# A change to a kernel

A Trainium2 kernel in raw Bass. Each change is traced through the code before it is run; then its result is given, and at the end why.

## The inputs

From the reference program:

~~~python
kernel_name = 'mk_adaln_ffn_d1_seqx_r8_ca1eb2'
~~~

The reference program's inputs, by name, type and shape:

~~~text
x: float32 [64, 32, 512]
cond_128: float32 [64, 128]
L0_cond_W0: float32 [128, 128]
L0_cond_b0: float32 [128]
L0_cond_W1: float32 [128, 128]
L0_cond_b1: float32 [128]
L0_cond_W2: float32 [128, 8]
L0_cond_b2: float32 [8]
L0_cond_weight: float32 [8, 32, 32, 1]
L0_cond_bias_k: float32 [8, 32]
L0_ffn_w_gate: float32 [256, 512]
L0_ffn_s_wgate: float32 [256]
L0_ffn_w_up: float32 [256, 512]
L0_ffn_s_wup: float32 [256]
L0_ffn_w_down: float32 [512, 256]
L0_ffn_s_wdown: float32 [512]
L0_ffn_inv_gate: float32 [512]
L0_ffn_inv_up: float32 [512]
L0_ffn_inv_inter: float32 [256]
~~~

## The kernel

This version passes the check below.

~~~python
from contextlib import ExitStack
import concourse.bass as bass
from concourse import mybir
ALU = mybir.AluOpType
ACT = mybir.ActivationFunctionType
AX_X = mybir.AxisListType.X
F32 = mybir.dt.float32
BF16 = mybir.dt.bfloat16
FP16 = mybir.dt.float16
U16 = mybir.dt.uint16
I32 = mybir.dt.int32
FP16_ONE = 0x3C00
BF16_ONE = 0x3F80
P = 128
QMAX = 127.0
SCALE_FLOOR = 1e-08
SWIGLU_LIMIT = 10.0
HALF_OFFSET = 1536.0
ROUND_MAGIC = 1.5 * 2.0**23 + float(0x6600)
LAG = dict(mix=-1, y=-1, xs=0, amax=2, scale=2, quant=2, turn=3, qT=3, gate_up=3, gate=4, silu=4, siluw=4, up=4,
           inter=4, xi=4, amax_i=5, scale_i=5, quant_i=5, turn_i=6, qiT=6, down=6, res=6)
SCALE_I_SLOT = LAG["scale_i"] - LAG["scale"]
def cond_columns(HID, B, K):
    at, where = 0, {}
    for name, n in (("emb", B), ("w0", HID), ("w1", HID), ("w2", K), ("b0", 1), ("b1", 1)):
        where[name] = (at, at + n)
        at += n
    return where, at
def top_half(ap):
    return ap.bitcast(BF16).rearrange("p (n two) -> p n two", two=2)[:, :, 1]
def low_fp16(ap):
    return ap.bitcast(FP16).rearrange("p (n two) -> p n two", two=2)[:, :, 0]
def adaln_ffn_kernel(nc: bass.Bass, x, cond_pack, b2, mix_stack, ident, w_gate_up, w_down, rows, out):
    ROWS, H = x.shape
    B, K = b2.shape
    C = ROWS // B
    G = P // C
    T = ROWS // P
    I = w_down.shape[0]
    HC, IC = H // P, I // P
    HID = P
    cols, cond_width = cond_columns(HID, B, K)
    WARM_COLUMNS = 512
    WGU_LOADS = 2
    PARTS = 3
    QUAD = 32
    STACK = PARTS * QUAD
    MIX_WIDTH = C * C + C
    MIX_CUTS = (0, MIX_WIDTH // 2, MIX_WIDTH)
    SLOTS = T + SCALE_I_SLOT
    DRAIN = T - 1 + LAG["quant"] + 1
    LAST = T - 1
    AHEAD = LAG["gate_up"]
    UP_HALVES = 2
    TWO_READERS = (0, LAST)
    FIRST_HALVES = (slice(0, H // 2), slice(H // 2, H))
    XS_BUFS, Y_BUFS, RES_BUFS, XI_BUFS = 4, 4, 4, 3
    x_tiles = x.rearrange("(t p) h -> t p h", p=P)
    out_tiles = out.rearrange("(t p) h -> t p h", p=P)
    with ExitStack() as ctx:
        def sb(name, shape, dt=F32):
            return ctx.enter_context(nc.sbuf_tensor(name, shape, dt))
        def sem(name):
            return ctx.enter_context(nc.semaphore(name))
        cond = sb("cond", [P, cond_width])
        b2_sb = sb("b2_sb", [B, K])
        mix = sb("mix", [STACK, MIX_WIDTH])
        eyes = sb("eyes", [P, 2 * P], U16)
        eye16 = eyes[:, 0:P].bitcast(FP16)
        eye_bf = eyes[0:B, P:P + B].bitcast(BF16)
        wgu = sb("wgu", [P, PARTS, HC, 2 * I])
        wd = sb("wd", [P, PARTS, IC, H])
        row_sb = sb("row_sb", list(rows.shape))
        swd = row_sb[:, 0:H]
        inv_gu = row_sb[:, H:3 * H].rearrange("p (n h) -> p n h", n=2)
        swg, swu, inv_i = (row_sb[:, 3 * H + n * I:3 * H + (n + 1) * I] for n in range(3))
        ones = sb("ones", [P, 1])
        h1 = sb("h1", [HID, B])
        h2 = sb("h2", [HID, B])
        logits = sb("logits", [B, K])
        neg_max = sb("neg_max", [B, 1])
        exps = sb("exps", [B, K])
        exp_sum = sb("exp_sum", [B, 1])
        exp_rsum = sb("exp_rsum", [B, 1])
        att = sb("att", [B, QUAD // K, K])
        attT = sb("attT", [STACK, G, QUAD], BF16)
        blocks = sb("blocks", [P, C + 1, QUAD])
        low_sum = sb("low_sum", [P, WGU_LOADS])
        split_flag = sb("split_flag", [1, 1], I32)
        low_out = sb("low_out", [P, HC * 2 * I // WGU_LOADS], BF16)
        warm = sb("warm", [1, 3])
        warm_in = sb("warm_in", [P, WARM_COLUMNS], BF16)
        x_sb = sb("x_sb", [P, T, H])
        y = sb("y", [P, Y_BUFS, H], BF16)
        xs = sb("xs", [P, XS_BUFS, 2, H])
        qT = sb("qT", [P, 2, 2 * HC, P], BF16)
        glu = sb("glu", [P, 2, I])
        inter = sb("inter", [P, 2, I], BF16)
        xi = sb("xi", [P, XI_BUFS, I])
        qiT = sb("qiT", [P, 2, IC, P], BF16)
        res = sb("res", [P, RES_BUFS, H])
        last_up = sb("last_up", [P, I])
        amax = sb("amax", [P, SLOTS, 3])
        scales = sb("scales", [P, SLOTS, 3, 4])
        rscales = sb("rscales", [P, SLOTS, 3, 4])
        def gu_scale(of, c, half):
            return of[:, c, 0, half:half + 1]
        def inter_scale(of, c):
            return of[:, c + SCALE_I_SLOT, 1, 0:1]
        bank = ctx.enter_context(nc.psum_tensor("bank", [P, 8, 512], F32))
        mix_ps = [bank[:, 0, :], bank[:, 1, :]]
        tr_ps = [bank[:, 2 + b, :].bitcast(FP16) for b in range(2)]
        gu_ps = [bank[:, 4, :], bank[:, 5, :]]
        up_ps = [bank[:, 4 + b, 0:I] for b in range(2)]
        tri_ps = bank[:, 6, :].bitcast(FP16)
        down_ps = bank[:, 7, :]
        first_ps = [bank[:, 2 * n, half] for n, half in enumerate(FIRST_HALVES)]
        agg_ps = [bank[:, 4, :], bank[:, 5, :], bank[:, 6, 0:C]]
        h_ps = [bank[:, 0, 0:B], bank[:, 1, 0:B]]
        logit_ps = bank[0:B, 2, 0:K]
        attT_ps = bank[0:STACK, 1, 128:128 + B // 2].bitcast(BF16)
        flag_ps = bank[0:1, 7, 0:1]
        warm_ps = bank[:, 3, :]
        cond_in = sem("cond_in")
        b2_in = sem("b2_in")
        mix_in = sem("mix_in")
        eye_in = sem("eye_in")
        wgu_in = [sem("wgu_first_in"), sem("wgu_second_in")]
        wd_in = sem("wd_in")
        swd_in = sem("swd_in")
        inv_in = sem("inv_in")
        glu_rows_in = sem("glu_rows_in")
        x_in = [sem(f"x_in_{t}") for t in range(T)]
        h_mm = sem("h_mm")
        h_act = sem("h_act")
        logit_mm = sem("logit_mm")
        softmax_step = sem("softmax_step")
        exp_done = sem("exp_done")
        mix_step = sem("mix_step")
        part_done = sem("part_done")
        attT_mm = sem("attT_mm")
        attT_done = sem("attT_done")
        agg_mm = sem("agg_mm")
        blocks_done = sem("blocks_done")
        attT_zeroed = sem("attT_zeroed")
        first_mixed = sem("first_mixed")
        first_y = sem("first_y")
        second_amax = sem("second_amax")
        gate_turned = sem("gate_turned")
        ones_done = sem("ones_done")
        att_zeroed = sem("att_zeroed")
        warm_set = sem("warm_set")
        amax_set = sem("amax_set")
        low_done = sem("low_done")
        flag_mm = sem("flag_mm")
        flag_done = sem("flag_done")
        wgu_split = sem("wgu_split")
        wd_scaled = sem("wd_scaled")
        wd_split_pool = sem("wd_split_pool")
        wd_split_dve = sem("wd_split_dve")
        out_stored = [sem(f"out_stored_{b}") for b in range(RES_BUFS)]
        mix_done = sem("mix_done")
        y_done = sem("y_done")
        xs_done = sem("xs_done")
        xs_gate_done = sem("xs_gate_done")
        xs_up_done = sem("xs_up_done")
        qT_up_done = sem("qT_up_done")
        amax_up_done = sem("amax_up_done")
        amax_done = sem("amax_done")
        scale_done = sem("scale_done")
        rscale_done = sem("rscale_done")
        qg_done = sem("qg_done")
        qu_done = sem("qu_done")
        tr_done = sem("tr_done")
        qT_done = sem("qT_done")
        gu_done = sem("gu_done")
        gate_done = sem("gate_done")
        silu_done = sem("silu_done")
        siluw_done = sem("siluw_done")
        up_done = sem("up_done")
        inter_done = sem("inter_done")
        xi_done = sem("xi_done")
        amax_i_done = sem("amax_i_done")
        qi_done = sem("qi_done")
        tri_done = sem("tri_done")
        qiT_done = sem("qiT_done")
        down_done = sem("down_done")
        res_done = sem("res_done")
        last_up_done = sem("last_up_done")
        last_product_done = sem("last_product_done")
        last_xi_done = sem("last_xi_done")
        last_down_done = sem("last_down_done")
        last_res_done = sem("last_res_done")
        last_stored = sem("last_stored")
        def wait_tile(eng, s, c):
            if c >= 0:
                eng.wait_ge(s, c + 1)
        def has(s, stage):
            return 0 <= s - LAG[stage] < T
        def rscales_ready(eng, slot):
            eng.wait_ge(rscale_done, slot + 1)
        def wgu_rows(n):
            return slice(n * HC // WGU_LOADS, (n + 1) * HC // WGU_LOADS)
        def turned(c, half):
            return tr_ps[(c + half) % 2 if c in TWO_READERS else c % 2][:, half * H:(half + 1) * H]
        LAST_HALVES = (slice(0, H // 2), slice(H // 2, H))
        def down_bank(c):
            return {LAST - 2: bank[:, 0, :], LAST - 1: bank[:, 1, :]}.get(c, down_ps)
        last_down_ps = [bank[:, 3, :], down_ps]
        def turned_inter(c):
            return (tr_ps[0] if c in (LAST - 2, LAST) else tri_ps)[:, 0:I]
        def less_top_half(rest, whole):
            return nc.vector.scalar_tensor_tensor(out=rest, in0=whole, scalar=1.0, in1=top_half(whole), op0=ALU.mult, op1=ALU.subtract)
        def weigh(product, value, weights):
            return nc.vector.scalar_tensor_tensor(out=product, in0=value, scalar=1.0, in1=weights, op0=ALU.mult, op1=ALU.mult)
        def split_wd(eng, part, i):
            whole = wd[:, part - 1, i, :]
            if eng is nc.vector:
                return less_top_half(wd[:, part, i, :], whole)
            return eng.tensor_tensor(wd[:, part, i, :], whole, top_half(whole), ALU.subtract)
        def bias_of(c):
            return blocks[:, C, c:c + 1]
        def low_halves(n):
            flat = wgu[:, 0, wgu_rows(n)].rearrange("p c n -> p (c n)").bitcast(U16)
            return flat.rearrange("p (n two) -> p n two", two=2)[:, :, 0]
        block = ctx.enter_context(nc.Block())
        @block.sync
        def _(sp):
            def load_x(t):
                sp.dma_start(x_sb[:, t, :], x_tiles[t]).then_inc(x_in[t], 16)
            def load_wgu(n):
                sp.dma_start(wgu[:, 0, wgu_rows(n)],
                             w_gate_up.rearrange("(c p) n -> p c n", p=P)[:, wgu_rows(n)]).then_inc(wgu_in[n], 16)
            sp.dma_start(cond[:], cond_pack).then_inc(cond_in, 16)
            sp.dma_start(wd[:, 0], w_down.rearrange("(c p) n -> p c n", p=P)).then_inc(wd_in, 16)
            sp.dma_start(row_sb[:, 0:H], rows[:, 0:H]).then_inc(swd_in, 16)
            load_wgu(0)
            load_x(0)
            load_wgu(1)
            sp.dma_start(row_sb[:, H:3 * H], rows[:, H:3 * H]).then_inc(inv_in, 16)
            load_x(1)
            load_x(2)
            load_x(3)
            sp.dma_start(row_sb[:, 3 * H:], rows[:, 3 * H:]).then_inc(glu_rows_in, 16)
            for t in range(4, T):
                load_x(t)
            for c in range(T - 1):
                wait_tile(sp, res_done, c)
                sp.dma_start(out_tiles[c], res[:, c % RES_BUFS, :]).then_inc(out_stored[c % RES_BUFS], 16)
            for n, half in enumerate(LAST_HALVES):
                sp.wait_ge(last_res_done, n + 1)
                sp.dma_start(out_tiles[T - 1][:, half], res[:, (T - 1) % RES_BUFS, half]).then_inc(last_stored, 16)
            for b in range(RES_BUFS):
                sp.wait_ge(out_stored[b], 16 * len(range(b, T - 1, RES_BUFS)))
            sp.wait_ge(last_stored, 16 * len(LAST_HALVES))
        @block.gpsimd
        def _(pool):
            nc.gpsimd.memset(ones[:], 1.0).then_inc(ones_done, 1)
            nc.gpsimd.memset(att[:], 0.0).then_inc(att_zeroed, 1)
            nc.gpsimd.memset(amax[:], 1.0).then_inc(amax_set, 1)
            nc.gpsimd.memset(attT[:], 0.0).then_inc(attT_zeroed, 1)
            pool.wait_ge(wd_in, 16)
            pool.wait_ge(swd_in, 16)
            pool.wait_ge(mix_step, 4)
            for i in range(IC):
                nc.gpsimd.tensor_tensor(wd[:, 0, i, :], wd[:, 0, i, :], swd, ALU.mult).then_inc(wd_scaled, 1)
            pool.wait_ge(inv_in, 16)
            def split_wd_again(i):
                pool.wait_ge(wd_split_dve, i + 1)
                split_wd(nc.gpsimd, 2, i).then_inc(wd_split_pool, 1)
            def split_wgu():
                pool.wait_ge(flag_done, 1)
                flag = pool.value_load(split_flag[0:1, 0:1], min_val=0, max_val=2**31 - 1)
                with pool.If(flag != 0):
                    for part in range(1, PARTS):
                        if part > 1:
                            pool.wait_ge(wgu_split, part - 1)
                        whole, rest = (wgu[:, n].rearrange("p c n -> p (c n)") for n in (part - 1, part))
                        nc.gpsimd.tensor_tensor(rest, whole, top_half(whole), ALU.subtract).then_inc(wgu_split, 1)
                pool.end_ifs()
            def weigh_silu(c):
                wait_tile(pool, silu_done, c)
                nc.gpsimd.tensor_tensor(glu[:, c % 2, :], glu[:, c % 2, :], swu, ALU.mult).then_inc(siluw_done, 1)
            def smooth_inter(c):
                wait_tile(pool, inter_done, c)
                wait_tile(pool, tri_done, c - XI_BUFS)
                nc.gpsimd.tensor_tensor(xi[:, c % XI_BUFS, :], inter[:, c % 2, :], inv_i, ALU.mult).then_inc(xi_done, 1)
            def weigh_half(c, half):
                return nc.gpsimd.tensor_tensor(xs[:, c % XS_BUFS, half], y[:, c % Y_BUFS, :], inv_gu[:, half], ALU.mult)
            wait_tile(pool, y_done, 0)
            cut = FIRST_HALVES[1]
            nc.gpsimd.tensor_tensor(xs[:, 0, 0, cut], y[:, 0, cut], inv_gu[:, 0, cut], ALU.mult).then_inc(xs_done, 1)
            for s in range(1, DRAIN):
                if has(s, "siluw"):
                    if s == LAG["siluw"]:
                        pool.wait_ge(glu_rows_in, 16)
                    weigh_silu(s - LAG["siluw"])
                if has(s, "xs"):
                    c = s - LAG["xs"]
                    wait_tile(pool, y_done, c)
                    wait_tile(pool, tr_done, c - XS_BUFS)
                    weigh_half(c, 0).then_inc(xs_gate_done, 1)
                if has(s, "xi"):
                    smooth_inter(s - LAG["xi"])
                if has(s, "xs"):
                    weigh_half(s - LAG["xs"], 1).then_inc(xs_done, 1)
                if s in (1, 2):
                    split_wd_again(s - 1)
                if s == 2:
                    split_wgu()
            weigh_silu(LAST - 1)
            smooth_inter(LAST - 1)
        @block.scalar
        def _(act):
            act.dma_start(mix[:], mix_stack).then_inc(mix_in, 16)
            act.dma_start(b2_sb[:], b2).then_inc(b2_in, 16)
            act.dma_start(eyes[:], ident).then_inc(eye_in, 16)
            act.wait_ge(ones_done, 1)
            nc.scalar.activation(warm[:, 0:1], ones[0:1, :], ACT.Gelu)
            for n, (h, bias) in enumerate(((h1, "b0"), (h2, "b1"))):
                act.wait_ge(h_mm, n + 1)
                nc.scalar.activation(h[:], h_ps[n], ACT.Gelu, bias=cond[:, cols[bias][0]:cols[bias][1]]).then_inc(h_act, 1)
            nc.scalar.activation(warm[:, 1:2], ones[0:1, :], ACT.Exp)
            act.wait_ge(softmax_step, 2)
            nc.scalar.activation(exps[:], logits[:], ACT.Exp, bias=neg_max[:], accum_out=exp_sum[:]).then_inc(exp_done, 1)
            nc.scalar.activation(warm[:, 2:3], ones[0:1, :], ACT.Silu)
            def sum_low_halves(n):
                act.wait_ge(wgu_in[n], 16)
                if n:
                    act.wait_ge(low_done, n)
                nc.scalar.activation(low_out[:], low_halves(n), ACT.Copy, accum_out=low_sum[:, n:n + 1]).then_inc(low_done, 1)
            def evict_y(c):
                wait_tile(act, mix_done, c)
                wait_tile(act, xs_done, c - Y_BUFS)
                wait_tile(act, xs_gate_done, c - Y_BUFS - 1)
                if c == Y_BUFS:
                    act.wait_ge(xs_up_done, 3)
                nc.scalar.activation(y[:, c % Y_BUFS, :], mix_ps[c % 2], ACT.Identity, bias=bias_of(c)).then_inc(y_done, 1)
            def quantise(c, half, done):
                nc.scalar.activation(xs[:, c % XS_BUFS, half, :], xs[:, c % XS_BUFS, half, :], ACT.Copy, bias=ROUND_MAGIC,
                                     scale=gu_scale(rscales, c, half)).then_inc(done, 1)
            for n in range(WGU_LOADS):
                sum_low_halves(n)
            act.wait_ge(blocks_done, 3)
            act.wait_ge(first_mixed, 1)
            nc.scalar.activation(y[:, 0, FIRST_HALVES[0]], first_ps[0], ACT.Identity, bias=bias_of(0)).then_inc(first_y, 1)
            wait_tile(act, mix_done, 0)
            nc.scalar.activation(y[:, 0, FIRST_HALVES[1]], first_ps[1], ACT.Identity, bias=bias_of(0)).then_inc(y_done, 1)
            evict_y(1)
            act.wait_ge(flag_mm, 1)
            nc.scalar.copy(split_flag[:].bitcast(F32), flag_ps).then_inc(flag_done, 1)
            evict_y(2)
            rscales_ready(act, 0)
            quantise(0, 0, qg_done)
            quantise(0, 1, qu_done)
            evict_y(3)
            def silu(c):
                wait_tile(act, gate_done, c)
                nc.scalar.activation(glu[:, c % 2, :], glu[:, c % 2, :], ACT.Silu).then_inc(silu_done, 1)
            def evict_qiT(c):
                wait_tile(act, tri_done, c)
                wait_tile(act, down_done, c - 2)
                nc.scalar.activation(qiT[:, c % 2].rearrange("p c n -> p (c n)"), turned_inter(c), ACT.Copy,
                                     bias=-HALF_OFFSET).then_inc(qiT_done, 1)
            def quantise_inter(c):
                rscales_ready(act, c + SCALE_I_SLOT)
                nc.scalar.activation(xi[:, c % XI_BUFS, :], xi[:, c % XI_BUFS, :], ACT.Copy, bias=ROUND_MAGIC,
                                     scale=inter_scale(rscales, c)).then_inc(qi_done, 1)
            for s in range(3, DRAIN):
                if has(s, "silu"):
                    silu(s - LAG["silu"])
                if has(s, "qiT"):
                    evict_qiT(s - LAG["qiT"])
                if has(s, "qT") and s > LAG["qT"]:
                    c = s - LAG["qT"]
                    wait_tile(act, tr_done, c)
                    wait_tile(act, gu_done, c - 2)
                    nc.scalar.activation(qT[:, c % 2].rearrange("p c n -> p (c n)"), tr_ps[c % 2], ACT.Copy,
                                         bias=-HALF_OFFSET).then_inc(qT_done, 1)
                if s == AHEAD + 1:
                    evict_y(s)
                elif has(s, "y") and s > AHEAD:
                    evict_y(s - LAG["y"])
                if has(s, "quant"):
                    c = s - LAG["quant"]
                    rscales_ready(act, c)
                    quantise(c, 0, qg_done)
                    quantise(c, 1, qu_done)
                if s == AHEAD + 1:
                    evict_y(s - LAG["y"])
                if has(s, "quant_i"):
                    quantise_inter(s - LAG["quant_i"])
            wait_tile(act, tr_done, LAST)
            wait_tile(act, gu_done, LAST - 2)
            nc.scalar.activation(qT[:, LAST % 2, 0:HC].rearrange("p c n -> p (c n)"), turned(LAST, 0), ACT.Copy,
                                 bias=-HALF_OFFSET).then_inc(qT_done, 1)
            silu(LAST - 1)
            evict_qiT(LAST - 3)
            quantise_inter(LAST - 2)
            evict_qiT(LAST - 2)
            silu(LAST)
            quantise_inter(LAST - 1)
            evict_qiT(LAST - 1)
            quantise_inter(LAST)
            evict_qiT(LAST)
        @block.vector
        def _(dve):
            def scale_slot(slot):
                if slot < T:
                    wait_tile(dve, amax_done, slot)
                if 0 <= slot - SCALE_I_SLOT < T:
                    wait_tile(dve, amax_i_done, slot - SCALE_I_SLOT)
                nc.vector.tensor_scalar(scales[:, slot, :, 0:2], amax[:, slot, :].unsqueeze(1).broadcast_to((P, 2, 3)),
                                        1.0 / QMAX, SCALE_FLOOR, ALU.mult, ALU.max).then_inc(scale_done, 1)
                dve.wait_ge(scale_done, slot + 1)
                nc.vector.reciprocal(rscales[:, slot, :, 0:2], scales[:, slot, :, 0:2]).then_inc(rscale_done, 1)
            def gate(c):
                wait_tile(dve, gu_done, c)
                nc.vector.scalar_tensor_tensor(out=glu[:, c % 2, :], in0=gu_ps[c % 2][:, 0:I], scalar=gu_scale(scales, c, 0),
                                               in1=swg, op0=ALU.mult, op1=ALU.mult).then_inc(gate_done, 1)
            def amax_inter(c, xi_ready):
                wait_tile(dve, xi_ready, c)
                nc.vector.tensor_reduce(amax[:, c + SCALE_I_SLOT, 2:3], xi[:, c % XI_BUFS, :], AX_X, ALU.max,
                                        apply_absolute_value=True).then_inc(amax_i_done, 1)
            def up(c):
                wait_tile(dve, siluw_done, c)
                nc.vector.scalar_tensor_tensor(out=up_ps[c % 2], in0=gu_ps[c % 2][:, I:2 * I], scalar=gu_scale(scales, c, 1),
                                               in1=glu[:, c % 2, :], op0=ALU.mult, op1=ALU.mult).then_inc(up_done, 1)
            def clip(c):
                wait_tile(dve, xi_done, c - 2)
                nc.vector.tensor_scalar(inter[:, c % 2, :], up_ps[c % 2], SWIGLU_LIMIT, -SWIGLU_LIMIT,
                                        ALU.min, ALU.max).then_inc(inter_done, 1)
            def add_x(c):
                wait_tile(dve, down_done, c)
                if c >= RES_BUFS:
                    dve.wait_ge(out_stored[c % RES_BUFS], 16 * (c // RES_BUFS))
                nc.vector.scalar_tensor_tensor(out=res[:, c % RES_BUFS, :], in0=down_bank(c), scalar=inter_scale(scales, c),
                                               in1=x_sb[:, c, :], op0=ALU.mult, op1=ALU.add).then_inc(res_done, 1)
            columns = warm_in[:].rearrange("p (n two) -> p n two", two=2)
            for n, value in enumerate((1.3671875, -0.7265625)):
                nc.vector.memset(columns[:, :, n], value).then_inc(warm_set, 1)
            def split_mix(rows, part):
                cut = mix[rows, MIX_CUTS[part]:MIX_CUTS[part + 1]]
                nc.vector.tensor_tensor(cut, cut, top_half(cut), ALU.subtract).then_inc(mix_step, 1)
            once, twice = slice(0, 2 * QUAD), slice(0, QUAD)
            dve.wait_ge(mix_in, 16)
            split_mix(once, 0)
            split_mix(once, 1)
            dve.wait_ge(logit_mm, 1)
            dve.wait_ge(b2_in, 16)
            nc.vector.tensor_tensor(logits[:], logit_ps, b2_sb[:], ALU.add).then_inc(softmax_step, 1)
            dve.wait_ge(softmax_step, 1)
            nc.vector.tensor_reduce(neg_max[:], logits[:], AX_X, ALU.max, negate=True).then_inc(softmax_step, 1)
            dve.wait_ge(mix_step, 1)
            split_mix(twice, 0)
            dve.wait_ge(exp_done, 1)
            dve.wait_ge(att_zeroed, 1)
            nc.vector.reciprocal(exp_rsum[:], exp_sum[:]).then_inc(softmax_step, 1)
            dve.wait_ge(softmax_step, 3)
            nc.vector.tensor_scalar(att[:, 0, :], exps[:], exp_rsum[:], None, ALU.mult).then_inc(part_done, 1)
            for part in range(1, PARTS):
                dve.wait_ge(part_done, part)
                less_top_half(att[:, part, :], att[:, part - 1, :]).then_inc(part_done, 1)
            dve.wait_ge(mix_step, 2)
            split_mix(twice, 1)
            dve.wait_ge(attT_mm, 1)
            dve.wait_ge(attT_zeroed, 1)
            nc.vector.tensor_copy(attT[:, :, 0:T], attT_ps.rearrange("p (t s) -> p s t", s=G)).then_inc(attT_done, 1)
            for n, outputs in enumerate((slice(0, C // 2), slice(C // 2, C), slice(C, C + 1))):
                dve.wait_ge(agg_mm, n + 1)
                nc.vector.transpose(blocks[:, outputs, :].rearrange("p o t -> p (o t)"), agg_ps[n]).then_inc(blocks_done, 1)
            dve.wait_ge(wd_scaled, IC)
            for i in range(IC):
                split_wd(nc.vector, 1, i).then_inc(wd_split_dve, 1)
            dve.wait_ge(inv_in, 16)
            dve.wait_ge(first_y, 1)
            for half in (1, 0):
                cut = FIRST_HALVES[0]
                weigh(xs[:, 0, half, cut], y[:, 0, cut], inv_gu[:, half, cut]).then_inc(xs_up_done, 1)
            wait_tile(dve, y_done, 0)
            cut = FIRST_HALVES[1]
            weigh(xs[:, 0, 1, cut], y[:, 0, cut], inv_gu[:, 1, cut]).then_inc(xs_up_done, 1)
            dve.wait_ge(amax_set, 1)
            dve.wait_ge(xs_up_done, 3)
            nc.vector.tensor_reduce(amax[:, 0, 1:2], xs[:, 0, 1, :], AX_X, ALU.max,
                                    apply_absolute_value=True).then_inc(amax_up_done, 1)
            wait_tile(dve, xs_done, 0)
            nc.vector.tensor_reduce(amax[:, 0, 0:1], xs[:, 0, 0, :], AX_X, ALU.max,
                                    apply_absolute_value=True).then_inc(amax_done, 1)
            dve.wait_ge(amax_up_done, 1)
            scale_slot(0)
            dve.wait_ge(xs_gate_done, 1)
            nc.vector.tensor_reduce(amax[:, 1, 0:1], xs[:, 1, 0, :], AX_X, ALU.max,
                                    apply_absolute_value=True).then_inc(second_amax, 1)
            wait_tile(dve, xs_done, 1)
            nc.vector.tensor_reduce(amax[:, 1, 1:2], xs[:, 1, 1, :], AX_X, ALU.max,
                                    apply_absolute_value=True).then_inc(amax_done, 1)
            dve.wait_ge(gate_turned, 1)
            nc.vector.tensor_scalar(qT[:, 0, 0:HC].rearrange("p c n -> p (c n)"), turned(0, 0), -HALF_OFFSET, None,
                                    ALU.add).then_inc(qT_done, 1)
            wait_tile(dve, tr_done, 0)
            nc.vector.tensor_scalar(qT[:, 0, HC:2 * HC].rearrange("p c n -> p (c n)"), turned(0, 1), -HALF_OFFSET, None,
                                    ALU.add).then_inc(qT_up_done, 1)
            dve.wait_ge(second_amax, 1)
            scale_slot(1)
            for s in range(LAG["gate"], DRAIN):
                if has(s, "gate"):
                    if s == LAG["gate"]:
                        dve.wait_ge(glu_rows_in, 16)
                    gate(s - LAG["gate"])
                if has(s, "amax"):
                    c = s - LAG["amax"]
                    wait_tile(dve, xs_done, c)
                    wait_tile(dve, xs_gate_done, c - 1)
                    nc.vector.tensor_reduce(amax[:, c, 0:2], xs[:, c % XS_BUFS], AX_X, ALU.max,
                                            apply_absolute_value=True).then_inc(amax_done, 1)
                if has(s, "amax_i"):
                    amax_inter(s - LAG["amax_i"], xi_done)
                scale_slot(s - LAG["scale"])
                if has(s, "up"):
                    up(s - LAG["up"])
                if has(s, "inter"):
                    wait_tile(dve, up_done, s - LAG["inter"])
                    clip(s - LAG["inter"])
                if has(s, "res"):
                    add_x(s - LAG["res"])
            gate(LAST - 1)
            wait_tile(dve, tr_done, LAST)
            nc.vector.tensor_scalar(qT[:, LAST % 2, HC:2 * HC].rearrange("p c n -> p (c n)"), turned(LAST, 1), -HALF_OFFSET, None,
                                    ALU.add).then_inc(qT_up_done, 1)
            amax_inter(LAST - 2, xi_done)
            scale_slot(LAST - 2 + SCALE_I_SLOT)
            up(LAST - 1)
            wait_tile(dve, up_done, LAST - 1)
            clip(LAST - 1)
            gate(LAST)
            nc.vector.scalar_tensor_tensor(out=last_up[:], in0=gu_ps[LAST % 2][:, I:2 * I], scalar=gu_scale(scales, LAST, 1),
                                           in1=swu, op0=ALU.mult, op1=ALU.mult).then_inc(last_up_done, 1)
            amax_inter(LAST - 1, xi_done)
            scale_slot(LAST - 1 + SCALE_I_SLOT)
            dve.wait_ge(last_up_done, 1)
            wait_tile(dve, silu_done, LAST)
            nc.vector.tensor_tensor(up_ps[LAST % 2], last_up[:], glu[:, LAST % 2, :], ALU.mult).then_inc(last_product_done, 1)
            dve.wait_ge(last_product_done, 1)
            clip(LAST)
            wait_tile(dve, inter_done, LAST)
            wait_tile(dve, tri_done, LAST - XI_BUFS)
            nc.vector.tensor_tensor(xi[:, LAST % XI_BUFS, :], inter[:, LAST % 2, :], inv_i, ALU.mult).then_inc(last_xi_done, LAST + 1)
            amax_inter(LAST, last_xi_done)
            scale_slot(LAST + SCALE_I_SLOT)
            for c in range(LAST - 3, LAST):
                add_x(c)
            b = (T - 1) % RES_BUFS
            dve.wait_ge(out_stored[b], 16 * ((T - 1) // RES_BUFS))
            for n, half in enumerate(LAST_HALVES):
                dve.wait_ge(last_down_done, n + 1)
                nc.vector.scalar_tensor_tensor(out=res[:, b, half], in0=last_down_ps[n][:, half], scalar=inter_scale(scales, T - 1),
                                               in1=x_sb[:, T - 1, half], op0=ALU.mult, op1=ALU.add).then_inc(last_res_done, 1)
        @block.tensor
        def _(pe):
            def part(name):
                return cond[:, cols[name][0]:cols[name][1]]
            def keep_warm(times, columns=WARM_COLUMNS, into=warm_ps):
                for _ in range(times):
                    nc.tensor.matmul(into[:, 0:columns], warm_in[:, 0:P], warm_in[:, 0:columns], start=True, stop=True)
            pe.wait_ge(warm_set, 2)
            keep_warm(4)
            pe.wait_ge(cond_in, 16)
            nc.tensor.matmul(h_ps[0], part("w0"), part("emb"), start=True, stop=True).then_inc(h_mm, 1)
            keep_warm(1, WARM_COLUMNS // 2)
            pe.wait_ge(h_act, 1)
            nc.tensor.matmul(h_ps[1], part("w1"), h1[:], start=True, stop=True).then_inc(h_mm, 1)
            keep_warm(1, WARM_COLUMNS // 2)
            pe.wait_ge(h_act, 2)
            nc.tensor.matmul(logit_ps, h2[:], part("w2"), start=True, stop=True).then_inc(logit_mm, 1)
            keep_warm(3)
            pe.wait_ge(exp_done, 1)
            keep_warm(1)
            pe.wait_ge(part_done, 1)
            keep_warm(1, WARM_COLUMNS // 2)
            pe.wait_ge(part_done, PARTS)
            pe.wait_ge(eye_in, 16)
            for n in range(PARTS):
                last = nc.tensor.transpose(attT_ps[n * QUAD:(n + 1) * QUAD, :], top_half(att[:].rearrange("b a k -> b (a k)")), eye_bf)
            last.then_inc(attT_mm, 1)
            keep_warm(1, WARM_COLUMNS // 2)
            pe.wait_ge(attT_done, 1)
            for n, product in enumerate(agg_ps):
                pe.wait_ge(mix_step, (PARTS, 4, 4)[n])
                at = n * (C // 2) * C
                nc.tensor.matmul(product, attT[:].rearrange("p s t -> p (s t)"), top_half(mix[:, at:at + product.shape[-1]]),
                                 start=True, stop=True).then_inc(agg_mm, 1)
            keep_warm(2, WARM_COLUMNS // 2)
            def mix_tile(c):
                if c == 0:
                    pe.wait_ge(blocks_done, 2)
                pe.wait_ge(x_in[c], 16)
                wait_tile(pe, y_done, c - 2)
                pieces = list(zip(first_ps, FIRST_HALVES, (first_mixed, mix_done))) if c == 0 else [(mix_ps[c % 2], slice(0, H), mix_done)]
                for mixed, cut, done in pieces:
                    for b in range(G):
                        quarter = slice(b * C, (b + 1) * C)
                        last = nc.tensor.matmul(mixed[quarter, :], blocks[quarter, 0:C, c], x_sb[quarter, c, cut],
                                                start=True, stop=True)
                    last.then_inc(done, 1)
            def turn_tile(c):
                wait_tile(pe, qT_done, c - 2)
                if c == 1:
                    pe.wait_ge(qT_up_done, 1)
                if c == LAST:
                    wait_tile(pe, qT_done, c - 1)
                for half, done in enumerate((qg_done, qu_done)):
                    wait_tile(pe, done, c)
                    rounded = low_fp16(xs[:, c % XS_BUFS, half, :])
                    for h in range(HC):
                        last = nc.tensor.transpose(turned(c, half)[:, h * P:(h + 1) * P], rounded[:, h * P:(h + 1) * P], eye16)
                    if c == 0 and half == 0:
                        last.then_inc(gate_turned, 1)
                last.then_inc(tr_done, 1)
            def turn_inter(c):
                wait_tile(pe, qi_done, c)
                wait_tile(pe, qiT_done, c - (1 if c < LAST - 2 else 2))
                rounded = low_fp16(xi[:, c % XI_BUFS, :])
                for i in range(IC):
                    last = nc.tensor.transpose(turned_inter(c)[:, i * P:(i + 1) * P], rounded[:, i * P:(i + 1) * P], eye16)
                last.then_inc(tri_done, 1)
            def down(c, between=None):
                wait_tile(pe, qiT_done, c)
                if c == 0:
                    pe.wait_ge(wd_split_pool, IC)
                    pe.wait_ge(wd_split_dve, IC)
                if c < LAST - 2:
                    wait_tile(pe, res_done, c - 1)
                else:
                    wait_tile(pe, y_done, LAST)
                    wait_tile(pe, qT_done, LAST)
                    pe.wait_ge(qT_up_done, UP_HALVES)
                for n in range(PARTS):
                    for i in range(IC):
                        if between and (n, i) == (PARTS - 1, IC - 1):
                            between()
                        last = nc.tensor.matmul(down_bank(c), qiT[:, c % 2, i, :], top_half(wd[:, n, i]),
                                                start=(n == 0 and i == 0), stop=(n == PARTS - 1 and i == IC - 1))
                last.then_inc(down_done, 1)
            def gate_up(c, parts):
                b = c % 2
                if c == 0:
                    for n in range(WGU_LOADS):
                        pe.wait_ge(wgu_in[n], 16)
                    if parts > 1:
                        pe.wait_ge(wgu_split, PARTS - 1)
                wait_tile(pe, qT_done, c)
                wait_tile(pe, inter_done, c - 2)
                for half in range(2):
                    if half == 1 and c in TWO_READERS:
                        pe.wait_ge(qT_up_done, UP_HALVES if c == LAST else 1)
                    for n in range(parts):
                        for h in range(HC):
                            last = nc.tensor.matmul(gu_ps[b][:, half * I:(half + 1) * I], qT[:, b, half * HC + h, :],
                                                    top_half(wgu[:, n, h])[:, half * I:(half + 1) * I],
                                                    start=(n == 0 and h == 0), stop=(n == parts - 1 and h == HC - 1))
                last.then_inc(gu_done, 1)
            def steps(parts):
                for s in range(AHEAD, DRAIN):
                    if s == AHEAD + 1:
                        mix_tile(s)
                    if has(s, "turn"):
                        turn_tile(s - LAG["turn"])
                    if has(s, "turn_i"):
                        turn_inter(s - LAG["turn_i"])
                    if has(s, "mix") and s > AHEAD:
                        mix_tile(s - LAG["mix"])
                    if has(s, "down"):
                        down(s - LAG["down"])
                    if has(s, "gate_up"):
                        gate_up(s - LAG["gate_up"], parts)
                turn_tile(LAST)
                turn_inter(LAST - 3)
                gate_up(LAST, parts)
                turn_inter(LAST - 2)
                down(LAST - 3)
                down(LAST - 2, lambda: turn_inter(LAST - 1))
                down(LAST - 1, lambda: turn_inter(LAST))
                wait_tile(pe, res_done, LAST - 3)
                wait_tile(pe, qiT_done, LAST)
                for m, cut in enumerate(LAST_HALVES):
                    for n in range(PARTS):
                        for i in range(IC):
                            last = nc.tensor.matmul(last_down_ps[m][:, cut], qiT[:, LAST % 2, i, :], top_half(wd[:, n, i])[:, cut],
                                                    start=(n == 0 and i == 0), stop=(n == PARTS - 1 and i == IC - 1))
                    last.then_inc(last_down_done, 1)
            mix_tile(0)
            mix_tile(1)
            pe.wait_ge(low_done, WGU_LOADS)
            pe.wait_ge(ones_done, 1)
            for n in range(WGU_LOADS):
                last = nc.tensor.matmul(flag_ps, low_sum[:, n:n + 1], ones[:], start=(n == 0), stop=(n == WGU_LOADS - 1))
            last.then_inc(flag_mm, 1)
            mix_tile(2)
            mix_tile(AHEAD)
            pe.wait_ge(flag_done, 1)
            flag = pe.value_load(split_flag[0:1, 0:1], min_val=0, max_val=2**31 - 1)
            with pe.If(flag == 0):
                steps(1)
            with pe.Else():
                steps(PARTS)
            pe.end_ifs()
def build(nc, arrays, out_shape):
    args = [nc.dram_tensor(name, a.shape, mybir.dt.from_np(a.dtype), kind="ExternalInput").ap()
            for name, a in arrays.items()]
    args.append(nc.dram_tensor("out", out_shape, F32, kind="ExternalOutput").ap())
    adaln_ffn_kernel(nc, *args)
def kernel(x, cond_128, L0_cond_W0, L0_cond_b0, L0_cond_W1, L0_cond_b1, L0_cond_W2, L0_cond_b2, L0_cond_weight,
           L0_cond_bias_k, L0_ffn_w_gate, L0_ffn_s_wgate, L0_ffn_w_up, L0_ffn_s_wup, L0_ffn_w_down, L0_ffn_s_wdown,
           L0_ffn_inv_gate, L0_ffn_inv_up, L0_ffn_inv_inter):
    import numpy as np
    import concourse.bacc as bacc
    from concourse.bass_utils import run_bass_kernel_spmd
    B, C, H = x.shape
    K = L0_cond_W2.shape[1]
    mix = np.concatenate([np.asarray(L0_cond_weight).reshape(K, C * C), np.asarray(L0_cond_bias_k)], axis=1)
    identities = np.zeros((P, 2 * P), np.uint16)
    identities[np.arange(P), np.arange(P)] = FP16_ONE
    identities[np.arange(P), P + np.arange(P)] = BF16_ONE
    arrays = {
        "x": np.asarray(x).reshape(B * C, H),
        "cond_pack": np.concatenate([np.asarray(cond_128).T, L0_cond_W0, L0_cond_W1, L0_cond_W2,
                                     np.asarray(L0_cond_b0)[:, None], np.asarray(L0_cond_b1)[:, None]], axis=1),
        "b2": np.tile(np.asarray(L0_cond_b2)[None, :], (B, 1)),
        "mix_stack": np.tile(mix, (96 // K, 1)),
        "ident": identities,
        "w_gate_up": np.concatenate([np.asarray(L0_ffn_w_gate).T, np.asarray(L0_ffn_w_up).T], axis=1),
        "w_down": np.asarray(L0_ffn_w_down).T,
        "rows": np.tile(np.concatenate([L0_ffn_s_wdown, L0_ffn_inv_gate, L0_ffn_inv_up, L0_ffn_s_wgate, L0_ffn_s_wup,
                                        L0_ffn_inv_inter])[None, :], (P, 1)),
    }
    arrays = {name: np.ascontiguousarray(a) for name, a in arrays.items()}
    nc = bacc.Bacc("TRN2", target_bir_lowering=False, num_devices=1)
    build(nc, arrays, (B * C, H))
    r = run_bass_kernel_spmd(nc, [arrays], core_ids=[0])
    return r.results[0]["out"].reshape(B, C, H)
~~~

## The check

Each version is built for the chip and then run in the instruction-level simulator with its race detector on. The run must end, and the outputs must be finite and agree with the reference within bounds. A version can fail by a data race, a semaphore race, a deadlock, NaN or inf, wrong values, a read of memory that it has not written, or a refusal by the build. The simulator fills memory that was never written with NaN and refuses most reads of bytes that still belong to an earlier tile. The race detector takes semaphore waits and drains, with what follows from them, as order. Queue order serves between TensorE's matmuls and transposes, except in the row-tile case below; on another engine it does not order a compute instruction's write after an earlier compute instruction's read, whatever the distance. It also counts as data races, when nothing orders them, two engines on one PSUM bank and 32-partition quadrant, reads included; two matmuls from different row tiles of one tiling mode into one bank and quadrant; and two Pool instructions in which different Q7 cores both read or both write the same 16 partitions, the cores being counted from each operand's start partition. A wait on an engine's compute instruction covers its earlier compute instructions. Most reads of SBUF or PSUM bytes last written under another tensor's name are refused, padding included.

## Change 1, to the kernel above

~~~diff
--- before.py
+++ after.py
@@ -51,6 +51,8 @@
     DRAIN = T - 1 + LAG["quant"] + 1
     LAST = T - 1
     AHEAD = LAG["gate_up"]
+    PAIRED = 2
+    PAIRS = (T - PAIRED) // 2
     UP_HALVES = 2
     TWO_READERS = (0, LAST)
     FIRST_HALVES = (slice(0, H // 2), slice(H // 2, H))
@@ -65,9 +67,9 @@
         cond = sb("cond", [P, cond_width])
         b2_sb = sb("b2_sb", [B, K])
         mix = sb("mix", [STACK, MIX_WIDTH])
-        eyes = sb("eyes", [P, 2 * P], U16)
+        eyes = sb("eyes", [P, ident.shape[1]], U16)
         eye16 = eyes[:, 0:P].bitcast(FP16)
-        eye_bf = eyes[0:B, P:P + B].bitcast(BF16)
+        places = eyes[0:B, P:2 * P].bitcast(BF16)
         wgu = sb("wgu", [P, PARTS, HC, 2 * I])
         wd = sb("wd", [P, PARTS, IC, H])
         row_sb = sb("row_sb", list(rows.shape))
@@ -83,8 +85,10 @@
         exp_sum = sb("exp_sum", [B, 1])
         exp_rsum = sb("exp_rsum", [B, 1])
         att = sb("att", [B, QUAD // K, K])
-        attT = sb("attT", [STACK, G, QUAD], BF16)
+        attT = sb("attT", [STACK, P], BF16)
         blocks = sb("blocks", [P, C + 1, QUAD])
+        turned_bias = sb("turned_bias", [P, PAIRS])
+        x_turned = sb("x_turned", [P, PAIRS, H])
         low_sum = sb("low_sum", [P, WGU_LOADS])
         split_flag = sb("split_flag", [1, 1], I32)
         low_out = sb("low_out", [P, HC * 2 * I // WGU_LOADS], BF16)
@@ -118,7 +122,7 @@
         agg_ps = [bank[:, 4, :], bank[:, 5, :], bank[:, 6, 0:C]]
         h_ps = [bank[:, 0, 0:B], bank[:, 1, 0:B]]
         logit_ps = bank[0:B, 2, 0:K]
-        attT_ps = bank[0:STACK, 1, 128:128 + B // 2].bitcast(BF16)
+        attT_ps = bank[0:STACK, 1, 128:128 + P]
         flag_ps = bank[0:1, 7, 0:1]
         warm_ps = bank[:, 3, :]
         cond_in = sem("cond_in")
@@ -142,7 +146,8 @@
         attT_done = sem("attT_done")
         agg_mm = sem("agg_mm")
         blocks_done = sem("blocks_done")
-        attT_zeroed = sem("attT_zeroed")
+        bias_turned = sem("bias_turned")
+        x_turned_in = [sem(f"x_turned_in_{n}") for n in range(PAIRS)]
         first_mixed = sem("first_mixed")
         first_y = sem("first_y")
         second_amax = sem("second_amax")
@@ -218,8 +223,13 @@
             if eng is nc.vector:
                 return less_top_half(wd[:, part, i, :], whole)
             return eng.tensor_tensor(wd[:, part, i, :], whole, top_half(whole), ALU.subtract)
+        def second(c):
+            return c >= PAIRED and c % 2 == 1
         def bias_of(c):
-            return blocks[:, C, c:c + 1]
+            n = (c - PAIRED) // 2
+            return turned_bias[:, n:n + 1] if second(c) else blocks[:, C, c:c + 1]
+        def quarter(m):
+            return slice(m * C, (m + 1) * C)
         def low_halves(n):
             flat = wgu[:, 0, wgu_rows(n)].rearrange("p c n -> p (c n)").bitcast(U16)
             return flat.rearrange("p (n two) -> p n two", two=2)[:, :, 0]
@@ -227,6 +237,13 @@
         @block.sync
         def _(sp):
             def load_x(t):
+                if second(t):
+                    n = (t - PAIRED) // 2
+                    sp.dma_start(x_turned[C:, n, :], x_tiles[t][:P - C]).then_inc(x_turned_in[n], 16)
+                    sp.dma_start(x_turned[:C, n, :], x_tiles[t][P - C:]).then_inc(x_turned_in[n], 16)
+                else:
+                    load_x_straight(t)
+            def load_x_straight(t):
                 sp.dma_start(x_sb[:, t, :], x_tiles[t]).then_inc(x_in[t], 16)
             def load_wgu(n):
                 sp.dma_start(wgu[:, 0, wgu_rows(n)],
@@ -244,6 +261,8 @@
             sp.dma_start(row_sb[:, 3 * H:], rows[:, 3 * H:]).then_inc(glu_rows_in, 16)
             for t in range(4, T):
                 load_x(t)
+            for t in range(PAIRED + 1, T, 2):
+                load_x_straight(t)
             for c in range(T - 1):
                 wait_tile(sp, res_done, c)
                 sp.dma_start(out_tiles[c], res[:, c % RES_BUFS, :]).then_inc(out_stored[c % RES_BUFS], 16)
@@ -258,7 +277,6 @@
             nc.gpsimd.memset(ones[:], 1.0).then_inc(ones_done, 1)
             nc.gpsimd.memset(att[:], 0.0).then_inc(att_zeroed, 1)
             nc.gpsimd.memset(amax[:], 1.0).then_inc(amax_set, 1)
-            nc.gpsimd.memset(attT[:], 0.0).then_inc(attT_zeroed, 1)
             pool.wait_ge(wd_in, 16)
             pool.wait_ge(swd_in, 16)
             pool.wait_ge(mix_step, 4)
@@ -333,6 +351,8 @@
                 wait_tile(act, mix_done, c)
                 wait_tile(act, xs_done, c - Y_BUFS)
                 wait_tile(act, xs_gate_done, c - Y_BUFS - 1)
+                if c == PAIRED + 1:
+                    act.wait_ge(bias_turned, G)
                 if c == Y_BUFS:
                     act.wait_ge(xs_up_done, 3)
                 nc.scalar.activation(y[:, c % Y_BUFS, :], mix_ps[c % 2], ACT.Identity, bias=bias_of(c)).then_inc(y_done, 1)
@@ -406,12 +426,16 @@
         @block.vector
         def _(dve):
             def scale_slot(slot):
+                scale_up(slot)
+                invert(slot)
+            def scale_up(slot):
                 if slot < T:
                     wait_tile(dve, amax_done, slot)
                 if 0 <= slot - SCALE_I_SLOT < T:
                     wait_tile(dve, amax_i_done, slot - SCALE_I_SLOT)
                 nc.vector.tensor_scalar(scales[:, slot, :, 0:2], amax[:, slot, :].unsqueeze(1).broadcast_to((P, 2, 3)),
                                         1.0 / QMAX, SCALE_FLOOR, ALU.mult, ALU.max).then_inc(scale_done, 1)
+            def invert(slot):
                 dve.wait_ge(scale_done, slot + 1)
                 nc.vector.reciprocal(rscales[:, slot, :, 0:2], scales[:, slot, :, 0:2]).then_inc(rscale_done, 1)
             def gate(c):
@@ -432,6 +456,8 @@
                                         ALU.min, ALU.max).then_inc(inter_done, 1)
             def add_x(c):
                 wait_tile(dve, down_done, c)
+                if second(c):
+                    dve.wait_ge(x_in[c], 16)
                 if c >= RES_BUFS:
                     dve.wait_ge(out_stored[c % RES_BUFS], 16 * (c // RES_BUFS))
                 nc.vector.scalar_tensor_tensor(out=res[:, c % RES_BUFS, :], in0=down_bank(c), scalar=inter_scale(scales, c),
@@ -464,11 +490,13 @@
             dve.wait_ge(mix_step, 2)
             split_mix(twice, 1)
             dve.wait_ge(attT_mm, 1)
-            dve.wait_ge(attT_zeroed, 1)
-            nc.vector.tensor_copy(attT[:, :, 0:T], attT_ps.rearrange("p (t s) -> p s t", s=G)).then_inc(attT_done, 1)
+            nc.vector.tensor_copy(attT[:], attT_ps).then_inc(attT_done, 1)
             for n, outputs in enumerate((slice(0, C // 2), slice(C // 2, C), slice(C, C + 1))):
                 dve.wait_ge(agg_mm, n + 1)
                 nc.vector.transpose(blocks[:, outputs, :].rearrange("p o t -> p (o t)"), agg_ps[n]).then_inc(blocks_done, 1)
+            for m in range(G):
+                nc.vector.tensor_copy(turned_bias[quarter(m), :],
+                                      blocks[quarter((m + 1) % G), C, PAIRED + 1:T:2]).then_inc(bias_turned, 1)
             dve.wait_ge(wd_scaled, IC)
             for i in range(IC):
                 split_wd(nc.vector, 1, i).then_inc(wd_split_dve, 1)
@@ -516,12 +544,13 @@
                                             apply_absolute_value=True).then_inc(amax_done, 1)
                 if has(s, "amax_i"):
                     amax_inter(s - LAG["amax_i"], xi_done)
-                scale_slot(s - LAG["scale"])
                 if has(s, "up"):
                     up(s - LAG["up"])
+                scale_up(s - LAG["scale"])
                 if has(s, "inter"):
                     wait_tile(dve, up_done, s - LAG["inter"])
                     clip(s - LAG["inter"])
+                invert(s - LAG["scale"])
                 if has(s, "res"):
                     add_x(s - LAG["res"])
             gate(LAST - 1)
@@ -551,6 +580,7 @@
             for c in range(LAST - 3, LAST):
                 add_x(c)
             b = (T - 1) % RES_BUFS
+            dve.wait_ge(x_in[T - 1], 16)
             dve.wait_ge(out_stored[b], 16 * ((T - 1) // RES_BUFS))
             for n, half in enumerate(LAST_HALVES):
                 dve.wait_ge(last_down_done, n + 1)
@@ -581,14 +611,15 @@
             pe.wait_ge(part_done, PARTS)
             pe.wait_ge(eye_in, 16)
             for n in range(PARTS):
-                last = nc.tensor.transpose(attT_ps[n * QUAD:(n + 1) * QUAD, :], top_half(att[:].rearrange("b a k -> b (a k)")), eye_bf)
+                last = nc.tensor.matmul(attT_ps[n * QUAD:(n + 1) * QUAD, :], top_half(att[:].rearrange("b a k -> b (a k)")), places,
+                                        start=True, stop=True)
             last.then_inc(attT_mm, 1)
             keep_warm(1, WARM_COLUMNS // 2)
             pe.wait_ge(attT_done, 1)
             for n, product in enumerate(agg_ps):
                 pe.wait_ge(mix_step, (PARTS, 4, 4)[n])
                 at = n * (C // 2) * C
-                nc.tensor.matmul(product, attT[:].rearrange("p s t -> p (s t)"), top_half(mix[:, at:at + product.shape[-1]]),
+                nc.tensor.matmul(product, attT[:], top_half(mix[:, at:at + product.shape[-1]]),
                                  start=True, stop=True).then_inc(agg_mm, 1)
             keep_warm(2, WARM_COLUMNS // 2)
             def mix_tile(c):
@@ -598,11 +629,22 @@
                 wait_tile(pe, y_done, c - 2)
                 pieces = list(zip(first_ps, FIRST_HALVES, (first_mixed, mix_done))) if c == 0 else [(mix_ps[c % 2], slice(0, H), mix_done)]
                 for mixed, cut, done in pieces:
-                    for b in range(G):
-                        quarter = slice(b * C, (b + 1) * C)
-                        last = nc.tensor.matmul(mixed[quarter, :], blocks[quarter, 0:C, c], x_sb[quarter, c, cut],
+                    for m in range(G):
+                        last = nc.tensor.matmul(mixed[quarter(m), :], blocks[quarter(m), 0:C, c], x_sb[quarter(m), c, cut],
                                                 start=True, stop=True)
                     last.then_inc(done, 1)
+            def mix_pair(c):
+                n = (c - PAIRED) // 2
+                pe.wait_ge(x_in[c], 16)
+                pe.wait_ge(x_turned_in[n], 2 * 16)
+                wait_tile(pe, y_done, c - 1)
+                for m in range(G):
+                    nc.tensor.matmul(mix_ps[0][quarter(m), :], blocks[quarter(m), 0:C, c], x_sb[quarter(m), c, :],
+                                     start=True, stop=True)
+                    next_m = quarter((m + 1) % G)
+                    last = nc.tensor.matmul(mix_ps[1][quarter(m), :], blocks[next_m, 0:C, c + 1], x_turned[next_m, n, :],
+                                            start=True, stop=True)
+                last.then_inc(mix_done, 2)
             def turn_tile(c):
                 wait_tile(pe, qT_done, c - 2)
                 if c == 1:
@@ -663,13 +705,13 @@
             def steps(parts):
                 for s in range(AHEAD, DRAIN):
                     if s == AHEAD + 1:
-                        mix_tile(s)
+                        mix_pair(s)
                     if has(s, "turn"):
                         turn_tile(s - LAG["turn"])
                     if has(s, "turn_i"):
                         turn_inter(s - LAG["turn_i"])
-                    if has(s, "mix") and s > AHEAD:
-                        mix_tile(s - LAG["mix"])
+                    if has(s, "mix") and s > AHEAD + 1 and s % 2:
+                        mix_pair(s - LAG["mix"])
                     if has(s, "down"):
                         down(s - LAG["down"])
                     if has(s, "gate_up"):
@@ -696,8 +738,7 @@
             for n in range(WGU_LOADS):
                 last = nc.tensor.matmul(flag_ps, low_sum[:, n:n + 1], ones[:], start=(n == 0), stop=(n == WGU_LOADS - 1))
             last.then_inc(flag_mm, 1)
-            mix_tile(2)
-            mix_tile(AHEAD)
+            mix_pair(PAIRED)
             pe.wait_ge(flag_done, 1)
             flag = pe.value_load(split_flag[0:1, 0:1], min_val=0, max_val=2**31 - 1)
             with pe.If(flag == 0):
@@ -721,7 +762,10 @@
     mix = np.concatenate([np.asarray(L0_cond_weight).reshape(K, C * C), np.asarray(L0_cond_bias_k)], axis=1)
     identities = np.zeros((P, 2 * P), np.uint16)
     identities[np.arange(P), np.arange(P)] = FP16_ONE
-    identities[np.arange(P), P + np.arange(P)] = BF16_ONE
+    sample, per_tile, paired = np.arange(B), P // C, 2
+    tile, place = sample // per_tile, sample % per_tile
+    place = np.where((tile >= paired) & (tile % 2 == 1), (place + 1) % per_tile, place)
+    identities[sample, P + place * C + tile] = BF16_ONE
     arrays = {
         "x": np.asarray(x).reshape(B * C, H),
         "cond_pack": np.concatenate([np.asarray(cond_128).T, L0_cond_W0, L0_cond_W1, L0_cond_W2,
~~~

### Trace

1. The hunks, in order:
- Constants `PAIRED`, `PAIRS`.
- `eyes` sized from `ident`; `eye_bf` becomes `places`, [B, 128] bf16.
- `attT` becomes [STACK, P]; new `turned_bias` [P, PAIRS] and `x_turned` [P, PAIRS, H].
- `attT_ps` becomes 128 fp32 columns of bank 1.
- Semaphore `attT_zeroed` goes; `bias_turned` and `x_turned_in[n]` arrive.
- Helpers `second`, `bias_of`, `quarter`.
- SP: odd tiles from 3 load rotated into `x_turned`, and later straight into `x_sb`.
- Pool: the memset of `attT` goes.
- ACT: `evict_y(3)` waits `bias_turned`.
- DVE: `scale_slot` is split; x waits are added; the whole of `attT` is copied; four copies fill `turned_bias`; `up` moves ahead of `scale_up`.
- PE: a placement matmul replaces the transpose; `mix_pair` uses banks 0 and 1.
- Host: the placement matrix.

2. Sizes. `agg_ps` banks hold (C//2)*C = 512 columns, so C = 32 and G = 4. `tr_ps` holds 2H = 1024 fp16, so H = 512. B = 4T, and B is at most 128. PAIRS = (T-2)//2, and `PAIRED + 1:T:2` gives the same count for even T. `x_turned` adds 2 KiB per pair; against the mid-size buffers here (`wgu` 24 KiB for I = 256, `xs` 16 KiB) no limit is near.

3. Placement matmul. `top_half(att)` is bf16 [B, 32] and `places` is bf16 [B, 128], so the output is 32 partitions by 128 fp32 columns. The three outputs lie in quadrants 0, 1 and 2 of bank 1, all from the row tile at partition 0. Bank 1 was last read by the ACT `h_ps[1]` activation; PE waited `h_act` >= 2 before `logit_ps`. Each sum has one nonzero term, a bf16 value, so copying to bf16 loses nothing. Every column of `attT` is now written, so the removed memset and its wait leave nothing unset.

4. Does sample placement match? A sample sits in column place*32 + tile. The aggregate puts it on that partition, and the 32x32 transpose puts its weights at `blocks[quarter(place), o, tile]`. For odd tiles from 3, place is (place+1)%4. `x_turned[C:]` gets tile rows 0..95 and `x_turned[:C]` gets rows 96..127, so quarter m+1 holds rows of quarter m. `mix_pair` multiplies `blocks[next_m, 0:C, c + 1]` by `x_turned[next_m, n]` into `mix_ps[1][quarter(m)]`. For m = 3, `next_m` is quarter 0, holding rows 96..127. The values agree.

5. Does `mix_pair` clash between row tiles? Row tile m writes bank 0 quadrant m, and row tile m+1 writes bank 1 quadrant m. Within one pair no bank and quadrant repeats. Across pairs, pair 2 waits `y_done` >= 2 and pair 4 waits `y_done` >= 4, so the former contents were evicted and their matmuls finished. At the tail, `down(LAST-2)` waits `y_done` for LAST. This closes.

6. Counts. `mix_done` is 1, 2, then 4 after pair 2, then 6 after pair 4. `evict_y(2)` needs 3 and `evict_y(3)` needs 4. Pair 4 is at s = 4, pair 6 at s = 5, pair 8 at s = 7, and the last, T-2, at s = T-3, which is odd. Pair 6 waits `y_done` >= 6; ACT evicts y(5) in its s = 4 trip, which needs only PE work from s = 4 and earlier. No cycle appears. `x_turned_in[n]` gets two increments of 16 and is only awaited at 32, its full total.

7. x reads. `add_x(c)` for odd c waits `x_in[c]`, and the last tile waits `x_in[T - 1]`. Each has one straight load. The loads precede the store loop on SP and wait on nothing.

8. Split of `scale_slot`. `scale_up` still waits `amax_done` and `amax_i_done`, and `invert` waits `scale_done` >= slot+1. `up(c)` reads `scales` of slot c, computed earlier with its `scale_done` wait passed. `siluw_done` for that tile does not depend on the current slot's `rscales`. ACT's quantise waits `rscale_done`. This closes.

9. The `turned_bias` copies. The third transpose writes `blocks[:, C:C+1, :]` after `dve.wait_ge(agg_mm, 3)` and does `.then_inc(blocks_done, 1)`. The very next DVE instruction is `nc.vector.tensor_copy(turned_bias[quarter(m), :], blocks[quarter((m + 1) % G), C, PAIRED + 1:T:2])`. Is there a wait on `blocks_done` >= 3 between them? The loop `for m in range(G):` holds no wait, and none stands before it. The only waits on `blocks_done` are ACT's (3) and PE's (2). `agg_mm` >= 3 shows that PE finished the product, not that DVE finished its own transpose.

10. Does the DVE queue cover this read after write? The Trainium skill, VectorE page, states that the per-op DRAIN does not make a same-engine read-after-write safe, and that a copy of a tile's tail written by the previous op reads stale columns. Here m = 0 directly follows the writer. Its bytes are partitions 32..63 of row C, which that transpose writes.

11. Might the quadrant hold save it? By the same page's model, a copy whose input starts in quadrant 1 after SBUF reads starting in quadrant 0 is held until earlier instructions finish, so silicon may return right values. The detector, however, takes only semaphore waits and drains, with what follows from them, as order between these two instructions; a hold is neither. The pair therefore stays unordered in the check. Copies m = 1..3 have no wait either.

12. Consumers of `turned_bias`: `act.wait_ge(bias_turned, G)` at c = 3 needs all four copies, and later odd tiles follow on ACT after it. That side closes, but it does not order the copies after the transpose.

13. Weighing. Placement, rotation, banks, counts and x loads all hold. The single fault is the missing order between the third transpose's write of `blocks[:, C]` and the `turned_bias` copies that read it. It lies on the straight path, before any output, on every schedule. The forecast is a data race.

Verdict before the run: it fails with a data race (chance of passing: 6 in 100).

### Result

The version failed with a data race.

~~~text
RaceCondition: Single-core race (core 0)
READ(blocks) without proper synchronization with prior op WRITE(blocks) which is DVE instruction #16, but this READ is only synchronized with DVE instructions through #13.
Prior Instruction I-608 : DVE StreamTranspose wait:S[agg_mm]>=3 out=[dt.float32@blocks_set+1024:[[1056, 128], [1, 32]]] in=[dt.float32@bank_set+3072:[[4096, 128], [1, 32]]]  update:S[blocks_done]++1
Current Instruction I-609 : DVE TensorCopy out=[dt.float32@turned_bias_set:[[7, 32], [1, 7]]] in=[dt.float32@blocks_set+34819:[[1056, 32], [2, 7]]]  update:S[bias_turned]++1
~~~

## Trying a fix

Step 9 found it, and step 11 explains why the check still reports it: I-608, DVE #16, is the third transpose, and I-609 is the `m = 0` copy into `turned_bias`, ordered only through #13. A repair needs `blocks_done` >= 3 before all four copies.

~~~diff
--- before.py
+++ after.py
@@ -495,4 +495,5 @@
                 dve.wait_ge(agg_mm, n + 1)
                 nc.vector.transpose(blocks[:, outputs, :].rearrange("p o t -> p (o t)"), agg_ps[n]).then_inc(blocks_done, 1)
+            dve.wait_ge(blocks_done, 3)
             for m in range(G):
                 nc.vector.tensor_copy(turned_bias[quarter(m), :],
~~~

The three transposes are the only increments of `blocks_done` and come earlier in the DVE queue, so the wait is met without any other engine and orders all four copies after #16. It adds no cycle and no space. The remaining risk is a later fault hidden by this one, in the pair matmuls or the split `scale_slot`; the counts and bank waits there, recounted, hold, so a pass is likely. Chance of passing: 91 in 100.

The patched version passed the check.

The patched version passes, which confirms the fault and shows that it hid no second one from the check; it was not run on a chip. The patch cures it: each copy now follows the end of the transpose whose row it reads. A count of 3 is the least that covers that transpose. The wait is not the only repair: a drain between the transpose and the copies would be order to the check too. What goes is any overlap of it with the copies; the change stays whole. No other place needs mending.

## Why change 1 failed

The rule is the check's: only waits and drains, with what follows from them, order a Vector read after an earlier Vector write. Awaiting the semaphore of the product that the writer reads reaches back to what came before that product, never to the writer itself.

Before the change no DVE instruction read `blocks`. Its readers were on ACT and PE, and each engine waited on `blocks_done`.

By the held-instruction model of step 11, which no vendor document describes, a chip would likely read correct data here; not run.

The trace in hindsight. The forecast was right, and by the right cause. Step 9 decided it, and step 10 picked the exact copy that the message names. The message's seven columns give PAIRS = 7, so, with T even as the pairs need, T = 16 and B = 64, within the bounds of step 2; the last pair, 14, is then issued at s = 13, as step 6 has it. The patched version supports the placement, rotation, banks and counts of steps 4 to 6 as far as the check goes. Two sentences of the trace are too wide. In step 3 a sum has at most one nonzero term: a column without a sample sums to zero. In step 7 the wait in `add_x(c)` begins at c = 3, since `second(1)` is false; the load of tile 1 is covered by the wait of PE in `mix_tile(1)`, which `down_done` carries to DVE. Step 11's hold stays a model.

To carry over. When a change adds a Vector instruction that reads what an earlier Vector instruction wrote, look for a drain between them or a wait that covers the writer, on its own semaphore or on that of something ordered after it; a wait on the producer of the writer's input does not cover the writer.
